# A change to a kernel

A Trainium2 kernel in raw Bass. Each change is traced through the code before it is run; then its result is given, and at the end why.

## The inputs

From the reference program:

~~~python
kernel_name = 'mk_decoder_preln_d1_seqx_r4_de07c7'
~~~

The reference program's inputs, by name, type and shape:

~~~text
x: float32 [8, 512, 256]
ctx_1024: float32 [8, 512, 256]
L0_attn_Wq: float32 [256, 256]
L0_attn_Wk: float32 [256, 256]
L0_attn_Wv: float32 [256, 256]
L0_attn_Wo: float32 [256, 256]
L0_ffn_w_gate: int32 [768, 256]
L0_ffn_w_up: int32 [768, 256]
L0_ffn_w_down: int32 [256, 768]
~~~

## The kernel

This version passes the check below. Parts that the changes do not touch are left out, as marked.

~~~python
import concourse.bass as bass
from concourse import mybir
from contextlib import ExitStack
def decoder_kernel(nc, x, ctx, wq, wk, wv, wo, w_gate, w_up, w_down, ramp, fill, masks, parts_dram, out):
    f32, bf16, f32r, i32 = mybir.dt.float32, mybir.dt.bfloat16, mybir.dt.float32r, mybir.dt.int32
    ALU, ACT, AX = mybir.AluOpType, mybir.ActivationFunctionType, mybir.AxisListType
    B, T, D = x.shape
    HD = 16
    NH = D // HD
    HID = w_gate.shape[1]
    NT = T // 128
    KC = D // 128
    NHID = HID // 128
    NG = 4
    GH = NH // NG
    HH = NH // 2
    ROWS = [(0, 0, 0, 3), (48, 0, 1, 2), (80, 0, 2, 1)]
    R_MAX = HD * 6 + 3
    R_ALL = R_MAX + 3
    S, X = 0, 1
    QS, KS, KX, QX = 0, 1, 2, 3
# ... lines 22 to 24 left out
    LAST = B - 1
# ... lines 26 to 33 left out
    EXPS = [sum(len(chunks(u, kt)) for kt in range(NT)) for u in (S, X)]
# ... lines 35 to 39 left out
    def is_at(t, value):
        return isinstance(t, int) and t == value
# ... lines 42 to 47 left out
    def exp_no(u, t, g, c):
        return NG * EXPS[S] * self_before(u, t) + NG * EXPS[X] * cross_before(u, t) + EXPS[u] * g + c
    def max_no(u, t, g, i):
        return GH * NT * job(u, t, g) + i
    SPLIT_PLACE = {(QS, 0): 0, (KS, 0): 1, (QS, 1): 2, (KS, 1): 3, (KX, 0): 4, (QX, 0): 5, (QX, 1): 6, (KX, 1): 7}
    def part_place(w, part):
        return part if w in (QS, QX) else 2 - part
    def split_no(w, m, t):
        place = SPLIT_PLACE[w, m]
# ... lines 57 to 63 stand in the diff
        (X, 2): [("v0", "v1"), ("mt", "ot"), ("kx0", ""), ("", "")],
        (X, 3): [("qx0", ""), ("mt", "ot"), ("qx1", ""), ("kx1", "")],
        (S, 0): [("", ""), ("mt", "ot"), ("", ""), ("", "")],
        (S, 1): [("", "yt0"), ("mt yt1", "ot"), ("gu0", "gu1"), ("gu2", "gu3")],
        (S, 2): [("gu4", "gu5"), ("mt", "ot"), ("dn0", "dn1"), ("gu6", "gu7")],
        (S, 3): [("gu8", "gu9"), ("mt", "ot"), ("gu10", "gu11"), ("", "dn2 dn3")],
        (FIRST, 0): [("", ""), ("mt", ""), ("", ""), ("", "")],
# ... lines 71 to 80 stand in the diff
    def side_bank(u, g, name):
        if name[:2] in ("mt", "ot"):
            return ALL.index((u, g, name)) % 2
        return [n for _, _, n in ALL].index(name) % 2
    def kind_no(name):
        kind = name.rstrip("0123456789")
        return kind, int(name[len(kind):] or 0)
    def sequence(u, name, t):
        kind, _ = kind_no(name)
# ... lines 90 to 93 left out
        return {"xt": t + 2, "qs": t + 2, "ks": t + 2, "v": t + 2, "at": t + 1, "wo": t + 1, "kx": t + 1, "qx": t + 1,
                "yt": t - 2, "gu": t - 2, "dn": t - 2}.get(kind, t)
    def present(u, t, g, name):
        kind, _ = kind_no(name)
        if not isinstance(t, int):
# ... lines 99 to 121 stand in the diff
        if u == S:
            return (S, 1, 0) if is_at(t, 0) else (X, t - 1, 0)
        return (X, LAST, 0) if is_at(t, LAST - 1) else (S, t + 2, 0)
    def prev_job(u, t, g):
        if g:
            return u, t, g - 1
        if u == S:
            return (S, 0, NG - 1) if is_at(t, 1) else (X, t - 2, NG - 1)
        return (X, LAST - 1, NG - 1) if is_at(t, LAST) else (S, t + 1, NG - 1)
    def max_job(u, t, g):
        if g < 2:
# ... lines 133 to 139 stand in the diff
            return es.enter_context(nc.sbuf_tensor(name, shape, dt))
        def sem(name):
            return es.enter_context(nc.semaphore(name))
        LQ = [sb("lq_self", [128, NH, T], bf16), sb("lq_cross", [128, NH, T], bf16)]
        LK = [sb("lk_self", [128, NH, T], bf16), sb("lk_cross", [128, NH, T], bf16)]
        V = [sb("v_self", [128, NT, NH, 2 * HD]), sb("v_cross", [128, NT, NH, 2 * HD])]
        P = [sb(f"probs{i}", [128, GH, T]) for i in range(2)]
        x_in = sb("x_in", [128, NT, D])
        ctx_in = sb("ctx_in", [128, NT, D])
        x1 = sb("x1", [128, NT, D])
# ... lines 150 to 157 left out
        parts = [sb(f"parts{i}", [128, 3, T], bf16) for i in range(2)]
        rest = [sb(f"rest{i}", [128, T]) for i in range(2)]
# ... lines 160 to 177 left out
        Wq, Wk, Wv = ([sb(f"w{n}_{a}", [128, KC, D], f32r) for a in ("hi", "lo")] for n in "qkv")
        Wg, Wu = ([sb(f"w{n}_{a}", [128, KC, HID], f32r) for a in ("hi", "lo")] for n in "gu")
        Wd = [sb(f"wd_{a}", [128, NHID, D], f32r) for a in ("hi", "lo")]
        wq_in, wk_in, wv_in = att[:, 0:KC, :], att[:, KC:2 * KC, :], x2[:, 0:KC, :]
        wg_in = P[0][:, :, :].rearrange("p h t -> p (h t)").bitcast(i32)[:, 0:KC * HID].rearrange("p (c n) -> p c n", c=KC)
        wu_in = P[1][:, :, :].rearrange("p h t -> p (h t)").bitcast(i32)[:, 0:KC * HID].rearrange("p (c n) -> p c n", c=KC)
        wd_in = [x1[:, :, :].bitcast(i32), x2[:, NT - (NHID - NT):NT, :].bitcast(i32)]
        score_ps = [es.enter_context(nc.psum_tensor(f"score_ps{i}", [128, 512], f32)) for i in range(RING)]
        max_ps = [es.enter_context(nc.psum_tensor(f"max_ps{i}", [128, 512], f32)) for i in range(MAX_RING)]
        pv_ps = es.enter_context(nc.psum_tensor("pv_ps", [128, 512], f32))
        side_ps = [es.enter_context(nc.psum_tensor(f"side{i}", [128, 512], f32)) for i in range(2)]
        s_const, s_w, s_wi, s_x, s_ctx, s_out = (sem(n) for n in ("const_in", "w_in", "wi_in", "x_in", "ctx_in", "out"))
# ... lines 190 to 193 left out
        s_set, s_ident, s_whi, s_w_set = sem("set"), sem("identity"), sem("w_hi"), sem("w_set")
        s_low, s_low_ps = sem("low_parts"), sem("low_ps")
        s_max_ps, s_max = sem("max_ps"), sem("max_taken")
        s_mpart, s_mt_ps, s_mt = sem("max_parts"), sem("mt_ps"), sem("mt_taken")
        s_score, s_exp, s_pv, s_pvout = sem("score_ps"), sem("exp"), sem("pv_ps"), sem("pv_taken")
        s_ot_ps, s_rden, s_ot = sem("ot_ps"), sem("rden"), sem("ot_taken")
        s_sp_ps, s_hi, s_rest, s_mid, s_lo = (sem(n) for n in ("split_ps", "part_hi", "part_rest", "part_mid", "part_lo"))
# ... lines 201 to 204 left out
        s_att_ps, s_att, s_wo_ps, s_x1, s_x2 = (sem(n) for n in ("attT_ps", "attT_taken", "wo_ps", "x1", "x2"))
# ... lines 206 to 211 left out
        def wait_apart(engine, semaphore, value):
            engine.wait_ge(semaphore, value)
            engine.sem_inc(s_carry, 1)
        @block.sync
        def _(sp):
            def load_x(t):
                if not is_at(t, 0):
                    wait_apart(sp, s_ln[0], NT * t)
                sp.dma_start(x_in[:, :, :], x[t, :, :].rearrange("(c p) d -> p c d", p=128)).then_inc(s_x, 16)
            def load_x_again(t):
                if is_at(t, 0):
                    wait_apart(sp, s_w_set, 7)
                else:
                    wait_apart(sp, s_moved, t)
                    wait_apart(sp, s_ln[1], NT * t)
                sp.dma_start(x1[:, :, :], x[t, :, :].rearrange("(c p) d -> p c d", p=128)).then_inc(s_again, 16)
            def load_ctx(t):
                if not is_at(t, 0):
                    wait_apart(sp, s_sp_ps, split_no(KX, 1, t - 1) + 1)
                    wait_apart(sp, s_vx, t)
                sp.dma_start(ctx_in[:, :, :], ctx[t, :, :].rearrange("(c p) d -> p c d", p=128)).then_inc(s_ctx, 16)
            def split(w, m, t):
                n = split_no(w, m, t)
                sp.wait_ge(s_lo, n + 1)
# ... lines 236 to 243 stand in the diff
                    sp.dma_start(to[row:row + HD * n_parts, HH * m:HH * m + HH, :],
                                 parts_dram[w, m, first:first + n_parts, :, :].rearrange("a (d h) c -> (a d) h c", h=HH)
                                 ).then_inc(s_rows[u][m], 16)
            def store(t):
                sp.wait_ge(s_y, NT * (t + 2))
                sp.dma_start(out[t, :, :].rearrange("(c p) d -> p c d", p=128), result(t)[:, :, :]).then_inc(s_out, 16)
            load_x(0)
            for to, w in ((wq_in, wq), (wk_in, wk), (wv_in, wv), (Wo[:, :, :], wo)):
                sp.dma_start(to, w.rearrange("(c p) n -> p c n", p=128)).then_inc(s_w, 16)
            sp.dma_start(maskb[:, :, :], masks[:, 0:2, :]).then_inc(s_const, 16)
            sp.dma_start(identb[:, :], masks[:, 2, :]).then_inc(s_const, 16)
            for u in (S, X):
                sp.dma_start(LQ[u][R_MAX - 3:R_MAX, :, :], fill).then_inc(s_const, 16)
                sp.dma_start(LK[u][R_MAX:R_ALL, :, :], fill).then_inc(s_const, 16)
                sp.dma_start(LK[u][R_MAX - 3:R_MAX, :, :], ramp[u, :, :, :]).then_inc(s_const, 16)
            load_ctx(0)
            sp.dma_start(wg_in, w_gate.rearrange("(c p) n -> p c n", p=128)).then_inc(s_wi, 16)
            sp.dma_start(wu_in, w_up.rearrange("(c p) n -> p c n", p=128)).then_inc(s_wi, 16)
            sp.dma_start(wd_in[0], w_down[0:128 * NT, :].rearrange("(c p) n -> p c n", p=128)).then_inc(s_wi, 16)
            sp.dma_start(wd_in[1], w_down[128 * NT:HID, :].rearrange("(c p) n -> p c n", p=128)).then_inc(s_wi, 16)
# ... lines 264 to 292 left out
            sp.wait_ge(s_out, 16 * (B + 1))
        @block.gpsimd
        def _(pool):
# ... lines 296 to 302 left out
            def norm(i, t):
                wait_apart(pool, s_aggr[i], NT * (t + 1))
                nc.gpsimd.tensor_scalar(var_eps[:, :], mv[:, :, 1], EPS, None, ALU.add).then_inc(s_vare[i], 1)
                pool.wait_ge(s_vare[i], t + 1)
                nc.gpsimd.tensor_tensor(rstd[:, :], var_eps[:, :], mhalf[:, :], ALU.pow).then_inc(s_rstd[i], 1)
            def max_parts(u, t, g):
                j, b = job(u, t, g), g % 2
                left = mxr[b]
                wait_apart(pool, s_max, max_no(u, t, g, GH * NT - 1) + 1)
                nc.gpsimd.tensor_copy(mxp[b][:, :, 0, :], mx[b][:, :, :]).then_inc(s_mpart, 1)
                pool.wait_ge(s_mpart, 5 * j + 1)
                nc.gpsimd.tensor_tensor(left[:, 0, :, :], mx[b][:, :, :], mxp[b][:, :, 0, :], ALU.subtract).then_inc(s_mpart, 1)
                wait_apart(pool, s_mpart, 5 * j + 2)
                nc.gpsimd.tensor_copy(mxp[b][:, :, 1, :], left[:, 0, :, :]).then_inc(s_mpart, 1)
                pool.wait_ge(s_mpart, 5 * j + 3)
                nc.gpsimd.tensor_tensor(left[:, 1, :, :], left[:, 0, :, :], mxp[b][:, :, 1, :], ALU.subtract).then_inc(s_mpart, 1)
                wait_apart(pool, s_mpart, 5 * j + 4)
# ... lines 320 to 327 stand in the diff
                if not is_at(t, 0):
                    pool.wait_ge(s_pv, NT * job(X, t - 1, NG))
                wait_apart(pool, s_ctx, 16 * (t + 1))
                nc.gpsimd.tensor_copy(V[X][:, :, :, 0:HD].rearrange("p c (m h) d -> p (c m) h d", m=2),
                                      ctx_in[:, :, :].rearrange("p c (m d h) -> p (c m) h d", m=2, d=HD)).then_inc(s_vx, 1)
            def move_x1(t):
                wait_apart(pool, s_x1, 2 * (t + 1))
                wait_apart(pool, s_out, 16 * (t + 1))
                nc.gpsimd.tensor_copy(x2[:, :, :], x1[:, :, :]).then_inc(s_moved, 1)
            def hidden_low(t, k):
                pool.wait_ge(s_hhi, 2 * NHID * t + k + 1)
                nc.gpsimd.tensor_tensor(hid[1][:, k % NHID, :], hid32[k % 2], hid[0][:, k % NHID, :].bitcast(f32),
                                        ALU.subtract).then_inc(s_hlo, 1)
            def side_work(name, t):
                kind, m = kind_no(name)
                if kind in ("qs", "ks", "kx", "qx"):
                    split({"qs": QS, "ks": KS, "kx": KX, "qx": QX}[kind], m, t)
                elif kind == "gu":
                    hidden_low(t, m)
            def attention(u, t):
                for g in range(NG):
                    for kt in range(NT):
                        for end in range(2):
                            for name, _ in beside(u, t, g, kt, end, back=1):
                                side_work(name, sequence(u, name, t))
                        if (u, g, kt) == (X, 0, 0) and not (isinstance(t, int) and t >= LAST - 1):
# ... lines 354 to 360 stand in the diff
                        if (u, g, kt) == (S, 2, 0) and not (isinstance(t, int) and t <= 1):
                            v_cross(t - 1)
                        if (u, g, kt) == (S, 0, 2) and is_at(t, 0):
                            v_cross(0)
                        if (u, g, kt) == (S, 1, 1) and is_at(t, 0):
                            norm(0, 1)
                    ahead = max_job(u, t, g)
                    if ahead:
                        max_parts(*ahead)
                for name, _ in beside(u, t, NG - 1, NT - 1, 1):
                    side_work(name, sequence(u, name, t))
# ... lines 372 to 379 stand in the diff
            for n, name in enumerate(AFTER_FIRST):
                side_work(name, sequence(X, name, -1))
                if n == 5:
                    max_parts(S, 1, 0)
                    norm(1, 0)
            max_parts(S, 1, 1)
            attention(S, 1)
            with pool.Fori(0, LAST - 1) as t:
# ... lines 388 to 396 stand in the diff
            attention(X, LAST)
            norm(2, LAST)
            for name in AFTER_FINAL:
                side_work(name, LAST)
        @block.tensor
        def _(pe):
# ... lines 403 to 411 left out
            def transpose4(src, m, at, sem_to, free):
                ps = side_ps[at]
                side_banks[at].take(free)
                for c in range(NT):
                    last = nc.tensor.transpose(ps[:, 128 * c:128 * c + 128], src[:, c, 128 * m:128 * m + 128], ident[:, :])
                last.then_inc(sem_to, 1)
            def passes(to, a, b, where_a, where_b, k, n, terms):
                for i, (x, y) in enumerate(terms):
                    last = nc.tensor.matmul(to, a[x][where_a], b[y][where_b], start=k == i == 0, stop=k == n - 1 and i == len(terms) - 1)
# ... lines 421 to 426 left out
            def project(w_sb, m, t, at, sem_to, free):
                side_banks[at].take(free)
                pe.wait_ge(s_xt, KC * (t + 1))
                for k in range(KC):
                    last = passes(side_ps[at][:, :], w_sb, aT, (slice(None), k, slice(128 * m, 128 * m + 128)),
                                        (slice(None), k, slice(None)), k, KC, ALL_TERMS)
                last.then_inc(sem_to, 1)
            def values(half, t, at):
                side_banks[at].take((s_v, 2 * t + half + 1))
                for c in range(2):
                    r = 2 * half + c
                    for k in range(KC):
                        last = passes(side_ps[at][:, 256 * c:256 * c + 256], aT, Wv,
                                            (slice(None), k, slice(128 * r, 128 * r + 128)), (slice(None), k, slice(None)), k, KC, ALL_TERMS)
                last.then_inc(s_v_ps, 1)
            def out_projection(half, t, at):
                ps = side_ps[at]
                side_banks[at].take((s_x1, 2 * t + half + 1))
                pe.wait_ge(s_att, KC * (t + 1))
                for c in range(2):
                    r = 2 * half + c
                    for k in range(KC):
                        last = nc.tensor.matmul(ps[:, 256 * c:256 * c + 256], oT[:, k, 128 * r:128 * r + 128],
                                                Wo[:, k, :], start=k == 0, stop=k == KC - 1)
                last.then_inc(s_wo_ps, 1)
            def max_transposes(u, t, g, at):
                j = job(u, t, g)
                side_banks[at].take((s_mt, j + 1))
                pe.wait_ge(s_mpart, 5 * j + 5)
                for c in range(NT):
                    last = nc.tensor.transpose(side_ps[at][:, :].bitcast(bf16)[0:3 * GH, 128 * c:128 * c + 128],
                                               mxp[g % 2][:, c, :, :].rearrange("p a h -> p (a h)"), identb[:, :])
                last.then_inc(s_mt_ps, 1)
            def out_transposes(u, t, g, at):
# ... lines 461 to 463 left out
                for c in range(NT):
                    last = nc.tensor.transpose(side_ps[at][:, 128 * c:128 * c + 128], pv_sb[:, 128 * c:128 * c + 128], ident[:, :])
                last.then_inc(s_ot_ps, 1)
            def gate_up(t, k, at, low_parts):
                half, i = k // NHID, k % NHID
                side_banks[at].take((s_hid, 2 * NHID * t + k + 1))
                pe.wait_ge(s_yt, KC * (t + 1))
                for j, w_sb in enumerate((Wg, Wu)):
                    for k in range(KC):
                        last = passes(side_ps[at][:, 256 * j:256 * j + 256], w_sb, aT,
                                            (slice(None), k, slice(128 * i, 128 * i + 128)),
                                            (slice(None), k, slice(256 * half, 256 * half + 256)), k, KC, GATE_UP[low_parts])
                last.then_inc(s_gu_ps, 1)
            def down(t, r, at, low_parts):
                side_banks[at].take((s_y, NT * (t + 1) + r + 1))
                pe.wait_ge(s_hlo, NHID * (2 * t + 2 + r // 2 + 1))
                for k in range(NHID):
                    last = passes(side_ps[at][:, 0:256], hid, Wd, (slice(None), k, slice(128 * (r % 2), 128 * (r % 2) + 128)),
                                        (slice(None), k, slice(None)), k, NHID, DOWN[low_parts])
                last.then_inc(s_dn_ps, 1)
            def side_work(u, t, g, name, tt, low_parts=True):
                (kind, m), at = kind_no(name), side_bank(u, g, name)
                if kind == "mt":
                    max_transposes(*next_job(u, t, g), at)
                elif kind == "ot":
                    out_transposes(*prev_job(u, t, g), at)
                elif kind == "xt":
                    pe.wait_ge(s_ln[0], NT * (tt + 1))
                    transpose4(ln, m, at, s_xt_ps, (s_xt, KC * tt + m + 1))
                elif kind == "yt":
                    pe.wait_ge(s_ln[2], NT * (tt + 1))
                    transpose4(ln, m, at, s_yt_ps, (s_yt, KC * tt + m + 1))
                elif kind in ("qs", "ks"):
                    w = QS if kind == "qs" else KS
                    project(Wq if w == QS else Wk, m, tt, at, s_sp_ps, (s_rest, split_no(w, m, tt) + 1))
                elif kind == "kx":
                    pe.wait_ge(s_ctx, 16 * (tt + 1))
                    transpose4(ctx_in, m, at, s_sp_ps, (s_rest, split_no(KX, m, tt) + 1))
                elif kind == "qx":
                    pe.wait_ge(s_ln[1], NT * (tt + 1))
                    transpose4(ln, m, at, s_sp_ps, (s_rest, split_no(QX, m, tt) + 1))
                elif kind == "at":
                    pe.wait_ge(s_ot, job(S, tt, NG - 1) + 1)
                    transpose4(att, m, at, s_att_ps, (s_att, KC * tt + m + 1))
                elif kind == "wo":
                    out_projection(m, tt, at)
                elif kind == "v":
                    values(m, tt, at)
                elif kind == "gu":
                    gate_up(tt, m, at, low_parts)
                else:
                    down(tt, m, at, low_parts)
            def max_product(u, t, g, i):
                n, b = max_no(u, t, g, i), max_bank(g, i)
                h, r = GH * g + i // NT, i % NT
                if i == 0 and g % 2 == 0:
                    pe.wait_ge(s_rows[u][g // 2], 16 * 6 * (t + 1))
                max_banks[b].take((s_max, n + 1))
                keys = 128 * (r + 1) if u == S else T
                last = nc.tensor.matmul(max_ps[b][:, 0:keys], LQ[u][0:R_MAX, h, 128 * r:128 * r + 128],
                                        LK[u][0:R_MAX, h, 0:keys], start=True, stop=u == X)
                if u == S:
                    last = nc.tensor.matmul(max_ps[b][:, keys - 128:keys], identb[:, :], maskb[:, 0, :],
                                            start=False, stop=True)
                last.then_inc(s_max_ps, 1)
            def scores(u, t, g, kt, c, heads):
                b, wd = score_bank(u, g, c), width(u, kt)
                score_banks[b].take((s_exp, exp_no(u, t, g, c) + 1))
                for i, hh in enumerate(heads):
                    h = GH * g + hh
                    last = nc.tensor.matmul(score_ps[b][:, wd * i:wd * i + wd], LK[u][0:R_ALL, h, 128 * kt:128 * kt + 128],
                                            LQ[u][0:R_ALL, h, T - wd:T], start=True, stop=u == X)
                    if u == S:
                        last = nc.tensor.matmul(score_ps[b][:, wd * i:wd * i + 128], identb[:, :], maskb[:, 1, :],
                                                start=False, stop=True)
                last.then_inc(s_score, 1)
            def weigh(u, t, g, kt):
                if kt == 0:
                    pv_bank.take((s_pvout, job(u, t, g) + 1))
                pe.wait_ge(s_exp, exp_no(u, t, g, sum(len(chunks(u, k)) for k in range(kt + 1)) - 1) + 1)
                wd = width(u, kt)
                for hh in range(GH):
                    last = nc.tensor.matmul(pv_ps[32 * hh:32 * hh + 32, T - wd:T], V[u][:, kt, GH * g + hh, :],
                                            P[kt % 2][:, hh, 0:wd], start=kt == 0, stop=kt == NT - 1)
                last.then_inc(s_pv, 1)
            def attention(u, t, trailing, low_parts=True):
                for g in range(NG):
                    pe.wait_ge(s_mrow[g % 2], 48 * (NG // 2 * (self_before(u, t) + cross_before(u, t)) + g // 2 + 1))
# ... lines 552 to 575 left out
            def loop_entry(t):
# ... lines 577 to 581 left out
                for c in range(EXPS[S] - RING, EXPS[S]):
                    score_banks[score_bank(S, NG - 1, c)].free = (s_exp, exp_no(S, t + 1, NG - 1, c) + 1)
            pe.wait_ge(s_ident, 2)
            pe.wait_ge(s_const, 16 * 8)
# ... lines 586 to 593 stand in the diff
                    max_product(S, 0, g, i)
                if g == 0:
                    max_transposes(S, 0, 0, 0)
            trailing = attention(S, 0, None)
            weigh(*trailing)
            out_transposes(S, 0, NG - 1, 0)
# ... lines 600 to 609 left out
            pe.wait_ge(s_ot, job(S, 1, NG - 2) + 1)
            pe.wait_ge(s_mt, job(X, 0, 0) + 1)
            pe.wait_ge(s_w_set, 7)
# ... lines 613 to 622 left out
            with pe.Fori(0, LAST - 1) as t:
                loop_entry(t)
                trailing = attention(X, t, (S, t + 1, NG - 1, NT - 1))
                both_ways(lambda low_parts: attention(S, t + 2, trailing, low_parts))
            loop_entry(LAST - 1)
# ... lines 628 to 644 stand in the diff
                for name in AFTER_FINAL:
                    side_work(S, LAST + 2, 0, name, LAST, low_parts)
            both_ways(final)
        @block.scalar
        def _(act):
            def max_rows(u, t, g, at):
                act.wait_ge(s_mt_ps, job(u, t, g) + 1)
                nc.scalar.copy(mT[g % 2][:, :], side_ps[at][:, :].bitcast(bf16)[0:3 * GH, 0:T]).then_inc(s_mt, 1)
            def max_rows_load(u, t, g):
                act.wait_ge(s_mt, job(u, t, g) + 1)
                for a in range(3):
                    act.dma_start(LQ[u][R_MAX + a:R_MAX + a + 1, GH * g:GH * g + GH, :],
                                  mT[g % 2][GH * a:GH * a + GH, :]).then_inc(s_mrow[g % 2], 16)
# ... lines 658 to 661 left out
            def high(w, m, t, at):
# ... lines 663 to 666 left out
                nc.scalar.activation(parts[b][:, part_place(w, 0), :], side_ps[at][:, :], ACT.Copy,
                                     scale=SCALE if w in (QS, QX) else 1.0).then_inc(s_hi, 1)
            def gate_tanh(t, k, at):
                act.wait_ge(s_gu_ps, 2 * NHID * t + k + 1)
                nc.scalar.activation(gate[k % 2], side_ps[at][:, 0:T // 2], ACT.Tanh, scale=W_SCALE / 2).then_inc(s_tanh, 1)
            def hidden_high(t, k):
                if k == NHID:
                    act.wait_ge(s_dn_ps, NT * t + 2)
                act.wait_ge(s_hid, 2 * NHID * t + k + 1)
                nc.scalar.copy(hid[0][:, k % NHID, :], hid32[k % 2]).then_inc(s_hhi, 1)
            def side_work(u, t, g, name, tt):
                (kind, m), at = kind_no(name), side_bank(u, g, name)
                if kind == "mt":
                    max_rows(*next_job(u, t, g), at)
                elif kind == "xt":
                    act.wait_ge(s_xt_ps, KC * tt + m + 1)
                    nc.scalar.copy(aT[0][:, m, :], side_ps[at][:, :]).then_inc(s_xhi, 1)
                elif kind == "yt":
                    act.wait_ge(s_yt_ps, KC * tt + m + 1)
                    nc.scalar.copy(aT[0][:, m, :], side_ps[at][:, :]).then_inc(s_yhi, 1)
                elif kind in ("qs", "ks", "kx", "qx"):
                    high({"qs": QS, "ks": KS, "kx": KX, "qx": QX}[kind], m, tt, at)
                elif kind == "at":
                    if m == 0 and not is_at(tt, 0):
                        act.wait_ge(s_hlo, 2 * NHID * tt)
                    act.wait_ge(s_att_ps, KC * tt + m + 1)
                    nc.scalar.copy(oT[:, m, :], side_ps[at][:, :]).then_inc(s_att, 1)
                elif kind == "v":
                    act.wait_ge(s_v_ps, 2 * tt + m + 1)
                    nc.scalar.copy(V[S][:, 2 * m:2 * m + 2, :, 0:HD],
                                   side_ps[at][:, :].rearrange("p (c h d) -> p c h d", c=2, d=HD)).then_inc(s_v, 1)
                elif kind == "gu":
                    gate_tanh(tt, m, at)
            def side_work_after(u, t, g, name, tt):
                kind, m = kind_no(name)
                if kind == "mt":
                    max_rows_load(*next_job(u, t, g))
                elif kind == "gu":
                    hidden_high(tt, m)
            def attention(u, t, trailing):
                for g in range(NG):
                    for kt in range(NT):
# ... lines 709 to 712 left out
                        for end, cs in enumerate(halves(u, kt)):
                            for c, heads in cs:
                                act.wait_ge(s_score, exp_no(u, t, g, c) + 1)
# ... lines 716 to 727 left out
            def first_rows(u, t, g, at):
                max_rows(u, t, g, at)
                max_rows_load(u, t, g)
# ... lines 731 to 733 left out
            act.wait_ge(s_w_set, 5)
            trailing = attention(S, 0, None)
            pv_out(*trailing)
            for n, name in enumerate(AFTER_FIRST):
                side_work(X, -1, 0, name, sequence(X, name, -1))
                if n == 7:
                    first_rows(S, 1, 0, 0)
            attention(S, 1, None)
            with act.Fori(0, LAST - 1) as t:
                trailing = attention(X, t, (S, t + 1, NG - 1))
# ... lines 744 to 758 stand in the diff
                side_work(S, LAST + 2, 0, name, LAST)
                if n:
                    side_work_after(S, LAST + 2, 0, AFTER_FINAL[n - 1], LAST)
        @block.vector
        def _(dve):
            def norm(i, src, t, tiles=range(NT)):
                for c in tiles:
                    nc.vector.bn_stats(stats[:, c, :], src[:, c, :]).then_inc(s_stat[i], 1)
                if tiles[-1] == NT - 1:
                    for c in range(NT):
                        wait_apart(dve, s_stat[i], NT * t + c + 1)
                        nc.vector.bn_aggr(mv[:, c, :], stats[:, c, :]).then_inc(s_aggr[i], 1)
            def norm_end(i, src, t, tiles=range(NT)):
                if tiles[0] == 0:
                    dve.wait_ge(s_rstd[i], t + 1)
                for c in tiles:
                    rows, to = src[:, c, :], ln[:, c, :]
                    if i == 1:
                        rows, to = rows.rearrange("p (m h d) -> p m d h", m=2, d=HD), to.rearrange("p (m d h) -> p m d h", m=2, d=HD)
                    nc.vector.tensor_scalar(to, rows, mv[:, c, 0:1], rstd[:, c:c + 1], ALU.subtract, ALU.mult).then_inc(s_ln[i], 1)
            def take_max(u, t, g, i):
                keys = 128 * (i % NT + 1) if u == S else T
                dve.wait_ge(s_max_ps, max_no(u, t, g, i) + 1)
                nc.vector.tensor_reduce(mx[g % 2][:, i % NT, i // NT:i // NT + 1], max_ps[max_bank(g, i)][:, 0:keys], AX.X,
                                        ALU.max, negate=True).then_inc(s_max, 1)
            def low(m, t, at, sem_hi, sem_lo):
                dve.wait_ge(sem_hi, KC * t + m + 1)
                nc.vector.tensor_tensor(aT[1][:, m, :], side_ps[at][:, :], aT[0][:, m, :].bitcast(f32), ALU.subtract).then_inc(sem_lo, 1)
            def left_over(w, m, t, at):
                n, b = split_no(w, m, t), SPLIT_PLACE[w, m] % 2
# ... lines 789 to 794 stand in the diff
                src = side_ps[at][:, :].rearrange("p (c h e) -> p c h e", c=NT, h=GH)
                nc.vector.reciprocal(rden[g % 2][:, :, :], src[:, :, :, HD]).then_inc(s_rden, 1)
                dve.wait_ge(s_rden, j + 1)
                to = att[:, :, HD * GH * g:HD * GH * (g + 1)].rearrange("p c (h d) -> p c h d", d=HD)
                nc.vector.tensor_tensor(to, src[:, :, :, 0:HD], rden[g % 2][:, :, :].unsqueeze(3).broadcast_to([128, NT, GH, HD]),
                                        ALU.mult).then_inc(s_ot, 1)
            def add_wo(t, half, at):
# ... lines 802 to 804 left out
                nc.vector.tensor_tensor(rows, side_ps[at][:, :].rearrange("p (c d) -> p c d", c=2), rows, ALU.add).then_inc(s_x1, 1)
            def add_att(t):
                dve.wait_ge(s_ot, job(X, t, NG - 1) + 1)
# ... lines 808 to 810 left out
            def hidden(t, k, at):
                n = 2 * NHID * t + k
                dve.wait_ge(s_hlo, 2 * NHID + n - 1)
# ... lines 814 to 823 left out
            def side_work(u, t, g, name, tt):
                (kind, m), at = kind_no(name), side_bank(u, g, name)
                if kind == "ot":
                    head_outputs(*prev_job(u, t, g), at)
                elif kind in ("qs", "ks", "kx", "qx"):
                    left_over({"qs": QS, "ks": KS, "kx": KX, "qx": QX}[kind], m, tt, at)
                elif kind == "xt":
                    low(m, tt, at, s_xhi, s_xt)
                elif kind == "yt":
                    low(m, tt, at, s_yhi, s_yt)
                elif kind == "wo":
                    add_wo(tt, m, at)
                elif kind == "gu":
# ... lines 837 to 842 stand in the diff
                    if place == (X, 0, 0, 0):
                        dve.wait_ge(s_x, 16 * (t + 3))
                        norm(0, x_in, t + 2, low_rows)
                    elif place == (X, 0, 0, 1):
                        norm(0, x_in, t + 2, high_rows)
                    elif place == (X, 0, 1, 1):
                        dve.wait_ge(s_hlo, 2 * NHID * (t + 1))
# ... lines 850 to 856 stand in the diff
                    elif place == (X, 1, 3, 1):
                        norm(1, x1, t + 1, high_rows)
                    elif place == (X, 2, 0, 1):
                        norm_end(1, x1, t + 1, low_rows)
                    elif place == (X, 2, 1, 0):
                        norm_end(1, x1, t + 1, high_rows)
                if u == S and not (isinstance(t, int) and t <= 1):
# ... lines 864 to 872 left out
                    elif place == (S, 1, 0, 0):
                        norm_end(2, result(t - 2), t - 2, high_rows)
                if u == S and is_at(t, 0):
                    if place == (S, 1, 0, 1):
                        dve.wait_ge(s_x, 16 * 2)
# ... lines 878 to 883 stand in the diff
                                                    apply_absolute_value=True).then_inc(s_low, 1)
                        dve.wait_ge(s_low, 3)
                        nc.vector.tensor_reduce(low_max[:, 3:4], low_max[:, 0:3], AX.X, ALU.max).then_inc(s_low, 1)
            def cross_out(t):
                add_att(t)
# ... lines 889 to 904 left out
            def split_weights(n, w_in, w_sb, k0, k1):
                nc.vector.tensor_copy(w_sb[0][:, k0:k1, :], w_in).then_inc(s_whi, 1)
                dve.wait_ge(s_whi, n + 1)
                nc.vector.tensor_tensor(w_sb[1][:, k0:k1, :], w_in, w_sb[0][:, k0:k1, :].bitcast(f32),
                                        ALU.subtract).then_inc(s_w_set, 1)
            dve.sem_inc(s_y, NT)
# ... lines 911 to 927 stand in the diff
            attention(S, 0)
            head_outputs(S, 0, NG - 1, 0)
            dve.wait_ge(s_low_ps, 1)
            nc.vector.tensor_reduce(low_any[:, :], side_ps[1][0:1, 0:128], AX.X, ALU.max).then_inc(s_low, 1)
            dve.wait_ge(s_low, 5)
            nc.vector.tensor_scalar(low_flag[:, :], low_any[:, :], 0.0, None, ALU.not_equal).then_inc(s_low, 1)
            for n, name in enumerate(AFTER_FIRST):
# ... lines 935 to 939 left out
                if name == "wo1":
                    dve.wait_ge(s_x1, 2)
                    norm(1, x1, 0)
            attention(S, 1)
            with dve.Fori(0, LAST - 1) as t:
                attention(X, t)
                attention(S, t + 2)
# ... lines 947 to 960 stand in the diff
            cross_out(LAST)
            dve.wait_ge(s_hlo, 2 * NHID * B)
            norm_end(2, x1, LAST)
            for name in AFTER_FINAL:
                side_work(S, LAST + 2, 0, name, LAST)
def kernel(**inputs):
# ... lines 967 to 972 left out
    B, T, D = a["x"].shape
    NH = 16
    def three_parts(v):
        parts = []
# ... lines 977 to 999 left out
    parts = nc.dram_tensor("parts_dram", (4, 2, 3, 128, T), mybir.dt.bfloat16, kind="Internal").ap()
# ... lines 1001 to 1004 left out
~~~

## The check

Each version is built for the chip and then run in the instruction-level simulator with its race detector on. The run must end, and the outputs must be finite and agree with the reference within bounds. A version can fail by a data race, a semaphore race, a deadlock, NaN or inf, wrong values, a read of memory that it has not written, or a refusal by the build. The simulator fills memory that was never written with NaN and refuses most reads of bytes that still belong to an earlier tile.

## Change 1, to the kernel above

~~~diff
--- before.py
+++ after.py
@@ -57,7 +57,7 @@
         if w in (QS, KS):
             return place if is_at(t, 0) else 8 * t - 4 + place
         return 8 * t + place if is_at(t, LAST) else 8 * t + 4 + place
-    FIRST, FINAL = "first", "final"
+    FIRST, NEXT, FINAL = "first", "next to last", "final"
     BESIDE = {
         (X, 0): [("", ""), ("mt", "ot"), ("", "xt0"), ("xt1", "qs0")],
         (X, 1): [("ks0", "at0"), ("mt at1", "ot"), ("wo0", "wo1"), ("qs1", "ks1")],
@@ -71,10 +71,14 @@
         (FIRST, 1): [("", ""), ("mt", "ot"), ("", ""), ("", "")],
         (FIRST, 2): [("xt0", "xt1"), ("mt", "ot"), ("qs0", ""), ("ks0", "")],
         (FIRST, 3): [("", ""), ("", "ot"), ("", ""), ("", "")],
-        (FINAL, 0): [("gu4", "gu5"), ("mt", ""), ("", "dn0"), ("dn1", "gu6")],
-        (FINAL, 1): [("gu7", ""), ("mt", "ot"), ("gu8", ""), ("gu9", "")],
-        (FINAL, 2): [("gu10", ""), ("mt", "ot"), ("gu11", ""), ("", "")],
-        (FINAL, 3): [("dn2", "dn3"), ("", "ot"), ("", ""), ("", "")],
+        (FINAL, 0): [("gu2", "gu3"), ("mt", "gu4"), ("gu5", ""), ("dn0", "dn1")],
+        (FINAL, 1): [("gu6", "gu7"), ("mt", "ot"), ("gu8", "gu9"), ("gu10", "")],
+        (FINAL, 2): [("gu11", ""), ("mt", "ot"), ("", "dn2"), ("dn3", "")],
+        (FINAL, 3): [("", ""), ("", "ot"), ("", ""), ("", "")],
+        (NEXT, 0): [("", ""), ("mt", "ot"), ("at0", "at1"), ("wo0", "wo1")],
+        (NEXT, 1): [("kx0", ""), ("mt", "ot"), ("", ""), ("qx0", "")],
+        (NEXT, 2): [("qx1", ""), ("mt", "ot"), ("kx1", ""), ("", "")],
+        (NEXT, 3): [("", ""), ("", "ot"), ("", ""), ("", "")],
     }
     PLACES = [(u, g, kt, end) for u in (X, S) for g in range(NG) for kt in range(NT) for end in range(2)]
     ALL = [(u, g, name) for u, g, kt, end in PLACES for name in BESIDE[u, g][kt][end].split()]
@@ -99,23 +103,21 @@
             return True
         if u == S and t == 1:
             return kind == "mt" or kind == "ot" and g > 0
-        if u == X and t == LAST - 1:
-            return kind not in ("xt", "qs", "ks", "v") and not (kind == "mt" and g == NG - 1)
         return True
     def beside(u, t, g, kt, end, back=0):
         n = PLACES.index((u, g, kt, end)) - back
         if n < 0 or PLACES[n][0] != u:
             return []
         _, g, kt, end = PLACES[n]
-        table = FIRST if u == S and is_at(t, 0) else FINAL if u == X and is_at(t, LAST) else u
+        table = FIRST if u == S and is_at(t, 0) else FINAL if u == X and is_at(t, LAST) else NEXT if u == X and is_at(t, LAST - 1) else u
         return [(name, g) for name in BESIDE[table, g][kt][end].split() if present(u, t, g, name)]
-    BEFORE_FIRST = ["xt0", "xt1", "qs0", "ks0", "qs1", "ks1", "v0", "v1"]
+    BEFORE_FIRST = ["xt0", "xt1", "qs0", "ks0", "v0", "v1", "qs1", "ks1"]
     AFTER_FIRST = ["at0", "at1", "qs1", "ks1", "wo0", "wo1", "v0", "v1", "kx0", "qx0", "qx1", "kx1"]
-    BEFORE_FINAL = ["gu0", "gu1", "gu2", "gu3"]
+    BEFORE_FINAL = ["yt0", "yt1", "gu0", "gu1"]
     AFTER_FINAL = ["yt0", "yt1"] + [f"gu{i}" for i in range(NHID + 1)] + ["dn0", "dn1"] + [
         f"gu{i}" for i in range(NHID + 1, 2 * NHID)] + ["dn2", "dn3"]
     PER_ITEM = 3
-    PER_GU = GH * NT // len(BEFORE_FINAL)
+    FINAL_MAXIMA = [8, 8, 12, 16, 16]
     def next_job(u, t, g):
         if g < NG - 1:
             return u, t, g + 1
@@ -133,7 +135,9 @@
             return u, t, g + 2
         if u == S:
             return None if is_at(t, 0) else (X, t - 1, g - 2)
-        return None if isinstance(t, int) and t >= LAST - 1 else (S, t + 2, g - 2)
+        if is_at(t, LAST - 1):
+            return (X, LAST, 0) if g == NG - 1 else None
+        return None if is_at(t, LAST) else (S, t + 2, g - 2)
     es = ExitStack()
     with es:
         def sb(name, shape, dt=f32):
@@ -236,8 +240,8 @@
                 sp.dma_start(parts_dram[w, m, :, :, :].rearrange("a p c -> p a c"),
                              parts[SPLIT_PLACE[w, m] % 2][:, :, :]).then_inc(s_parts_out, 16)
                 wait_apart(sp, s_parts_out, 16 * n + 16)
-                if w in (QX, KX) and m == 1 and not is_at(t, 0):
-                    wait_apart(sp, s_score, exp_no(X, t - 1, NG - 1, EXPS[X] - 1) + 1)
+                if w in (QX, KX) and not is_at(t, 0):
+                    wait_apart(sp, s_score, exp_no(X, t - 1, 2 * m + 1, EXPS[X] - 1) + 1)
                 u = S if w in (QS, KS) else X
                 for row, of_query, of_key, n_parts in ROWS:
                     to, first = (LQ[u], of_query) if w in (QS, QX) else (LK[u], of_key)
@@ -320,8 +324,9 @@
                 nc.gpsimd.tensor_copy(mxp[b][:, :, 2, :], left[:, 1, :, :]).then_inc(s_mpart, 1)
             def split(w, m, t):
                 n, b = split_no(w, m, t), SPLIT_PLACE[w, m] % 2
-                wait_apart(pool, s_rest, n + 1)
-                nc.gpsimd.tensor_copy(parts[b][:, part_place(w, 1), :], rest[b][:, :]).then_inc(s_mid, 1)
+                if not isinstance(t, int):
+                    wait_apart(pool, s_rest, n + 1)
+                    nc.gpsimd.tensor_copy(parts[b][:, part_place(w, 1), :], rest[b][:, :]).then_inc(s_mid, 1)
                 pool.wait_ge(s_mid, n + 1)
                 nc.gpsimd.tensor_tensor(parts[b][:, part_place(w, 2), :], rest[b][:, :], parts[b][:, part_place(w, 1), :], ALU.subtract).then_inc(s_lo, 1)
             def v_cross(t):
@@ -354,7 +359,7 @@
                             norm(0, t + 2)
                         if (u, g, kt) == (X, 0, 0) and not is_at(t, LAST):
                             move_x1(t)
-                        if (u, g, kt) == (X, 1, 3) and not is_at(t, LAST):
+                        if (u, g, kt) == ((X, 1, 0) if is_at(t, LAST - 1) else (X, 1, 3)) and not is_at(t, LAST):
                             norm(1, t + 1)
                         if (u, g, kt) == (S, 0, 3) and not (isinstance(t, int) and t <= 1):
                             norm(2, t - 2)
@@ -372,8 +377,8 @@
             pool.sem_inc(s_hlo, 2 * NHID)
             pool.wait_ge(s_set, 1)
             norm(0, 0)
-            for w, m in ((QS, 0), (KS, 0), (QS, 1), (KS, 1)):
-                split(w, m, 0)
+            for name in BEFORE_FIRST:
+                side_work(name, 0)
             max_parts(S, 0, 0)
             max_parts(S, 0, 1)
             attention(S, 0)
@@ -388,9 +393,8 @@
                 attention(X, t)
                 attention(S, t + 2)
             attention(X, LAST - 1)
+            norm(2, LAST - 1)
             v_cross(LAST)
-            norm(2, LAST - 1)
-            max_parts(X, LAST, 0)
             for name in BEFORE_FINAL:
                 side_work(name, LAST - 1)
             max_parts(X, LAST, 1)
@@ -586,8 +590,8 @@
             pe.wait_ge(s_w, 16 * 4)
             pe.wait_ge(s_set, 3)
             for name in BEFORE_FIRST:
-                if name == "qs0":
-                    pe.wait_ge(s_w_set, 3)
+                if name in ("qs0", "v0"):
+                    pe.wait_ge(s_w_set, 2 if name == "qs0" else 3)
                 side_work(X, -2, 0, name, 0)
             for g in range(2):
                 for i in range(GH * NT):
@@ -628,17 +632,14 @@
             trailing = attention(X, LAST - 1, (S, LAST, NG - 1, NT - 1))
             weigh(*trailing)
             out_transposes(X, LAST - 1, NG - 1, 0)
-            for i in range(GH * NT):
-                max_product(X, LAST, 0, i)
-            for name in ("yt0", "yt1"):
-                side_work(S, LAST + 1, 0, name, LAST - 1)
+            max_transposes(X, LAST, 0, 1)
             def final(low_parts):
+                for i in range(FINAL_MAXIMA[0]):
+                    max_product(X, LAST, 1, i)
                 for n, name in enumerate(BEFORE_FINAL):
                     side_work(S, LAST + 1, 0, name, LAST - 1, low_parts)
-                    for i in range(PER_GU * n, PER_GU * (n + 1)):
+                    for i in range(FINAL_MAXIMA[n], FINAL_MAXIMA[n + 1]):
                         max_product(X, LAST, 1, i)
-                    if n == 1:
-                        max_transposes(X, LAST, 0, 0)
                 trailing = attention(X, LAST, None, low_parts)
                 weigh(*trailing)
                 out_transposes(X, LAST, NG - 1, 0)
@@ -744,15 +745,11 @@
                 attention(S, t + 2, trailing)
             trailing = attention(X, LAST - 1, (S, LAST, NG - 1))
             pv_out(*trailing)
-            for name in ("yt0", "yt1"):
+            first_rows(X, LAST, 0, 1)
+            for name in BEFORE_FINAL:
                 side_work(S, LAST + 1, 0, name, LAST - 1)
-            for n, name in enumerate(BEFORE_FINAL):
-                side_work(S, LAST + 1, 0, name, LAST - 1)
-                if n:
-                    side_work_after(S, LAST + 1, 0, BEFORE_FINAL[n - 1], LAST - 1)
-                if n == 1:
-                    first_rows(X, LAST, 0, 0)
-            side_work_after(S, LAST + 1, 0, BEFORE_FINAL[-1], LAST - 1)
+            for name in BEFORE_FINAL:
+                side_work_after(S, LAST + 1, 0, name, LAST - 1)
             trailing = attention(X, LAST, None)
             pv_out(*trailing)
             for n, name in enumerate(AFTER_FINAL):
@@ -789,6 +786,9 @@
                 dve.wait_ge(s_hi, n + 1)
                 nc.vector.scalar_tensor_tensor(rest[b][:, :], side_ps[at][:, :], SCALE if w in (QS, QX) else 1.0,
                                                parts[b][:, part_place(w, 0), :], ALU.mult, ALU.subtract).then_inc(s_rest, 1)
+                if isinstance(t, int):
+                    dve.wait_ge(s_rest, n + 1)
+                    nc.vector.tensor_copy(parts[b][:, part_place(w, 1), :], rest[b][:, :]).then_inc(s_mid, 1)
             def head_outputs(u, t, g, at):
                 j = job(u, t, g)
                 dve.wait_ge(s_ot_ps, j + 1)
@@ -837,6 +837,7 @@
                     hidden(tt, m, at)
                 elif kind == "dn":
                     output(tt, m, at)
+            FFN_WEIGHTS_AT = [(S, 2, 1, 1), (S, 2, 3, 1)]
             def norm_step(u, t, g, kt, end):
                 place, low_rows, high_rows = (u, g, kt, end), range(NT // 2), range(NT // 2, NT)
                 if u == X and not (isinstance(t, int) and t >= LAST - 1):
@@ -850,7 +851,17 @@
                         norm_end(0, x_in, t + 2, low_rows)
                     elif place == (X, 0, 2, 0):
                         norm_end(0, x_in, t + 2, high_rows)
-                if u == X and not is_at(t, LAST):
+                if u == X and is_at(t, LAST - 1):
+                    if place == (X, 1, 0, 0):
+                        dve.wait_ge(s_x1, 2 * (t + 2))
+                        norm(1, x1, t + 1, low_rows)
+                    elif place == (X, 1, 0, 1):
+                        norm(1, x1, t + 1, high_rows)
+                    elif place == (X, 1, 1, 1):
+                        norm_end(1, x1, t + 1, low_rows)
+                    elif place == (X, 1, 2, 0):
+                        norm_end(1, x1, t + 1, high_rows)
+                elif u == X and not is_at(t, LAST):
                     if place == (X, 1, 3, 0):
                         dve.wait_ge(s_x1, 2 * (t + 2))
                         norm(1, x1, t + 1, low_rows)
@@ -878,6 +889,9 @@
                         norm(0, x_in, 1)
                     elif place == (S, 1, 2, 1):
                         norm_end(0, x_in, 1)
+                    elif place in FFN_WEIGHTS_AT:
+                        n = FFN_WEIGHTS_AT.index(place)
+                        split_weights(5 + n, *((wd_in[0], Wd, 0, NT), (wd_in[1], Wd, NT, NHID))[n])
                     elif place == (S, 3, 0, 1):
                         for i, w_sb in enumerate((Wg, Wu, Wd)):
                             nc.vector.tensor_reduce(low_max[:, i:i + 1], w_sb[1][:, :, :].bitcast(f32), AX.XY, ALU.max,
@@ -911,17 +925,17 @@
             dve.sem_inc(s_out, 16)
             dve.wait_ge(s_x, 16)
             norm(0, x_in, 0)
+            dve.wait_ge(s_w, 16 * 4)
+            split_weights(0, wq_in, Wq, 0, KC)
             norm_end(0, x_in, 0)
-            dve.wait_ge(s_w, 16 * 4)
-            for n, (w_in, w_sb) in enumerate(((wq_in, Wq), (wk_in, Wk), (wv_in, Wv))):
-                split_weights(n, w_in, w_sb, 0, KC)
+            split_weights(1, wk_in, Wk, 0, KC)
             for name in BEFORE_FIRST:
+                if name == "v0":
+                    split_weights(2, wv_in, Wv, 0, KC)
                 side_work(X, -2, 0, name, 0)
-            for n, (w_in, w_sb, k0, k1) in enumerate(((wg_in, Wg, 0, KC), (wu_in, Wu, 0, KC), (wd_in[0], Wd, 0, NT),
-                                                      (wd_in[1], Wd, NT, NHID)), 3):
-                if n == 1:
-                    dve.wait_ge(s_wi, 16 * 4)
-                split_weights(n, w_in, w_sb, k0, k1)
+            dve.wait_ge(s_wi, 16 * 4)
+            split_weights(3, wg_in, Wg, 0, KC)
+            split_weights(4, wu_in, Wu, 0, KC)
             for g in range(2):
                 for i in range(GH * NT):
                     take_max(S, 0, g, i)
@@ -947,14 +961,12 @@
             attention(X, LAST - 1)
             head_outputs(X, LAST - 1, NG - 1, 0)
             cross_out(LAST - 1)
-            for i in range(GH * NT):
-                take_max(X, LAST, 0, i)
+            for i in range(FINAL_MAXIMA[0]):
+                take_max(X, LAST, 1, i)
             norm_end(2, x2, LAST - 1)
-            for name in ("yt0", "yt1"):
-                side_work(S, LAST + 1, 0, name, LAST - 1)
             for n, name in enumerate(BEFORE_FINAL):
                 side_work(S, LAST + 1, 0, name, LAST - 1)
-                for i in range(PER_GU * n, PER_GU * (n + 1)):
+                for i in range(FINAL_MAXIMA[n], FINAL_MAXIMA[n + 1]):
                     take_max(X, LAST, 1, i)
             attention(X, LAST)
             head_outputs(X, LAST, NG - 1, 0)
~~~

### Trace

1. Hunks, in order.
   - BESIDE gains table NEXT and FINAL is rearranged: places of gu, dn, at, wo, kx, qx; banks side_ps.
   - `present` loses its LAST-1 filter. BEFORE_FIRST is reordered, BEFORE_FINAL is now yt0, yt1, gu0, gu1, and FINAL_MAXIMA is new.
   - `max_job` gives (X, LAST, 0) at g=3 of LAST-1.
   - SP `split`: the s_score wait now covers m=0 too.
   - Pool `split`: for int t the wait on s_rest and the middle-part copy go; DVE `left_over` makes that copy into parts[b] and increments s_mid.
   - Norm 1 at LAST-1 moves to (X,1,0) and following places, on Pool and DVE.
   - The Pool, PE, ACT and DVE tails are rewritten around job (X,LAST,0).
   - PE start: s_w_set waits of 2 and 3. DVE start: weight splits are interleaved.
   - Splits 5 and 6 (Wd, from wd_in in x1 and x2) move into attention(S,0) at (S,2,1,1) and (S,2,3,1).

2. NEXT against X. Splits keep the order kx0, qx0, qx1, kx1. With `8 * t + place` at LAST, kx0 is 8·LAST+4, and kx1 of LAST-1 is 8(LAST-1)+11 = 8·LAST+3, so numbers stay consecutive. `ot` in (NEXT,0) is prev_job (S,LAST,3) and precedes at0. wo1 stands at (0,3,1) and the norm at (1,0,0), the same one-place gap as (1,2,1) to (1,3,0) before. Its wait `2 * (t + 2)` is 2(LAST+1), which wo1 of LAST reaches.

3. kx0 now starts at (X,1,0,0), before the group 1 scores have read LK heads 4 to 7. Can its rows land too early? SP waits `exp_no(X, t - 1, 2 * m + 1, EXPS[X] - 1) + 1`; m=0 gives g=1, the last reader of that half, and m=1 gives g=3 as before. SP sends the parts to DRAM before this wait, and PE can issue the group 1 scores without those rows. No cycle appears.

4. s_mid now has two incrementing engines. Could a DVE increment satisfy a Pool wait meant for Pool's own copy? All int passes use DVE, loop passes use Pool.
   - Int to loop: Pool waits `s_mid, n + 1` for the int split before making its next increment, so the order holds.
   - Loop to int: the previous split is the loop's kx1. PE waits `s_rows[u][g // 2]` for X, m=1, before group 2 maxima of LAST-1, and max_job places those in g=0, before kx0's transpose. DVE's kx0 copy follows s_hi from that transpose. Ordered.

5. The DVE copy itself: `dve.wait_ge(s_rest, n + 1)` precedes its read of rest[b]. Pool's subtract waits on s_mid, which follows that copy. Operands are SBUF f32 to bf16, legal on this engine. The ScalarE wait guarding parts[b] against the previous DMA is in left-out lines.

6. max_job(X,LAST-1,3) supplies 16 maxima of (X,LAST,0); their s_rows[X][0] wait needs kx0 and qx0, the latter at (1,3,0). Pool runs max_parts at the end of g=3, hence the removed explicit call. PE's `max_transposes(X, LAST, 0, 1)` and ACT's `first_rows(X, LAST, 0, 1)` agree on bank 1. FINAL_MAXIMA gives 8, then ranges 8–8, 8–12, 12–16, 16–16 on both PE and DVE: 16 in all. Pool calls norm(2, LAST-1) before DVE's norm_end(2). No missing party.

7. FINAL gu/dn. gu0 and gu1 come first, then gu2 to gu5, dn0, dn1, gu6 to gu11, dn2, dn3. hidden_high at k=6 waits `NT * t + 2`, which dn0 and dn1 supply beforehand. hidden(k=1) waits s_hlo 24+12t'-like totals through the previous sequence only (2·NHID+n-1 with n=12t+1 gives 12+12t), so gu1 does not wait for gu0's low part. ACT's tanh for both before hidden_high is therefore live. gu5 to dn0 is two places apart, the gap of gu11 to dn2 in table S.

8. Start. PE waits s_w_set 2 before qs0 (Wq, Wk) and 3 before v0; DVE runs split 2 just before its own v0 and after ks0. ACT's `act.wait_ge(s_w_set, 5)` protects P, which holds wg_in and wu_in, read by splits 3 and 4, and both still precede attention(S,0). wd_in lies in x1 and x2[2:4]; SP's load_x_again(0) waits s_w_set 7. Those inputs are safe.

9. Who reads Wd now that splits 5 and 6 are late? At (S,3,0,1) DVE runs `nc.vector.tensor_reduce(low_max[:, i:i + 1], w_sb[1][:, :, :].bitcast(f32), AX.XY, ...` over Wg, Wu and Wd. It reads all six chunks of Wd[1]. Split 6 at (S,2,3,1) writes Wd[1][:, 4:6] with a subtract that increments s_w_set to 7. Inside split_weights the only wait is `dve.wait_ge(s_whi, n + 1)`, which stands before that subtract and covers the copy into Wd[0]. It also follows split 5's subtract, so chunks 0 to 3 are older work; chunks 4 and 5 are not covered.

10. Is there a wait between the two places that would cover it? (FIRST,2) has ks0 at (2,3,0) and "" at (2,3,1); (FIRST,3) opens with ("", ""). So no side work with its s_hi or s_rest waits is due at (2,3,1), (3,0,0) or (3,0,1). max_job(S,0,g≥2) is None, so no take_max with its s_max_ps wait falls there. The printed branch of (3,0,1) starts straight with the reduces; its `dve.wait_ge(s_low, 3)` comes after them. DVE's attention body is left out, so whether it lags side work past the split cannot be seen.

11. What covered it before? Splits 3 to 6 stood ahead of 32 take_max calls and the whole of groups 0 to 2. Waits on s_max_ps there depend, through PE's `max_banks[b].take((s_max, n + 1))`, on DVE instructions issued after split 6. That chain is gone for split 6.

12. Does queue order close it? The Trainium skill's VectorE page states that the DRAIN does not make a same-engine read-after-write safe and that a semaphore is needed. The same page says one intervening DVE op removed the stale read it measured, and here the Wg and Wu reduces intervene. So silicon may well read right values, yet that is not an ordering in semaphores. Elsewhere the kernel waits on DVE's own semaphore before such reads: s_whi, s_stat, s_rden, s_low, and the new s_rest wait.

13. Weighing. The parts handoff, the early kx0 rows and the tail close on printed lines. The open place is Wd[1][:, 4:6], written by split 6 and reduced one place later with no printed wait on s_w_set 7. It is met early, in attention(S,0), on every schedule. The forecast is a reported data race on Wd's low half; the remaining doubt is the left-out attention body and whether in-order execution with two ops between satisfies the detector.

Verdict before the run: it fails with a data race (chance of passing: 41 in 100).

### Result

The version failed with a data race.

~~~text
RaceCondition: Single-core race (core 0)
READ(wd_lo) without proper synchronization with prior op WRITE(wd_lo) which is DVE instruction #122, but this READ is only synchronized with DVE instructions through #121.
Prior Instruction I-9339 : DVE TensorTensor wait:S[w_hi]>=7 out=[dt.float32r@wd_lo_set+1024:[[1536, 128], [1, 512]]] in=[dt.int32@x2_set+512:[[1024, 128], [1, 512]], dt.float32@wd_hi_set+1024:[[1536, 128], [1, 512]]] op=AluOpType.subtract  update:S[w_set]++1
Current Instruction I-9342 : DVE TensorReduce out=[dt.float32@low_max_set+2:[[4, 128], [1, 1]]] in=[dt.float32@wd_lo_set:[[1536, 128], [256, 6], [1, 256]]] op=AluOpType.max axis=AxisListType.XY apply_absolute_value=True  update:S[low_parts]++1
~~~

## Why change 1 failed

Another version passed the same check. Against the failing version:

~~~diff
--- before.py
+++ after.py
@@ -893,6 +893,7 @@
                         n = FFN_WEIGHTS_AT.index(place)
                         split_weights(5 + n, *((wd_in[0], Wd, 0, NT), (wd_in[1], Wd, NT, NHID))[n])
                     elif place == (S, 3, 0, 1):
+                        dve.wait_ge(s_w_set, 7)
                         for i, w_sb in enumerate((Wg, Wu, Wd)):
                             nc.vector.tensor_reduce(low_max[:, i:i + 1], w_sb[1][:, :, :].bitcast(f32), AX.XY, ALU.max,
                                                     apply_absolute_value=True).then_inc(s_low, 1)
~~~

The change moves the two Wd splits into `attention(S,0)` through `FFN_WEIGHTS_AT`. Split 6 runs at (S,2,3,1). Its subtract writes `Wd[1]` chunks 4 and 5 (I-9339, DVE #122) and increments `s_w_set`. At (S,3,0,1) the loop over `(Wg, Wu, Wd)` reduces the whole of each `w_sb[1]`; for `Wd` that is all six chunks (I-9342).

The last wait the engine passed is `S[w_hi]>=7`, inside split 6 and before the subtract. It covers #121, the copy into `Wd[0]`, as the message says: "only synchronized with DVE instructions through #121".

In the kernel before the change all splits preceded the 32 `take_max` calls. PE's `max_banks[b].take((s_max, n + 1))` waits on later DVE reduces, so DVE's `s_max_ps` waits ordered the subtract.

The repair's `dve.wait_ge(s_w_set, 7)` waits for exactly that increment. It is a true ordering.

The deciding rule, in line with the message and the VectorE skill page, is that a same-engine read after write on VectorE needs a wait or an explicit drain in between. That page also measured one intervening DVE op removing the stale read. The Wg and Wu reduces stand between, so a chip was likely unharmed; not run.

On a chip. Only the checker objects to this; by the code and the pages no harm to the result on a chip follows (not run).

The trace in hindsight. The forecast was right. Step 9 decided it: it named the subtract of split 6, the reduce over all six chunks, and `s_whi` as the only wait, standing too early. Step 11 rightly names the lost `s_max_ps` chain.

Step 13 miscounts one distance: in `PLACES` the reduce at (S,3,0,1) is two places after split 6 at (S,2,3,1), with (S,3,0,0) between, not one place later. The forecast does not rest on that count. 

Step 10 left open whether DVE's left-out attention body lags side work past the split; step 5 rests on left-out ScalarE lines. The result settles the first: the read is synchronized only through #121, so no such wait intervened. It also settles step 13's doubt: in-order issue with two reduces between does not satisfy the checker. Step 5's doubt is not settled by the failure; the passing version keeps those lines and passes the simulator.

To carry over. When a producer is moved later on the same VectorE queue, find for each reader a wait that observes the producer's last instruction: an inner wait on an earlier step of it does not cover the final write, and waits formerly passed in between may be gone.
